# A change to a kernel

A Trainium2 kernel in raw Bass for eight cores. Each change is traced through the code before it is run; then its result is given, and at the end why.

## The inputs

From the reference program:

~~~python
kernel_name = 'mk_decoder_preln_d1_seqx_r8_67efe1'
~~~

The reference program's inputs, by name, type and shape, before any split over the cores:

~~~text
x: float32 [8, 256, 128]
ctx_1024: float32 [8, 256, 128]
mask_SxS2_ff0: float32 [256, 256]
L0_attn_qk_w: float32 [128, 256]
L0_attn_qk_b: float32 [256]
L0_attn_v_w: float32 [128, 128]
L0_attn_cproj_w: float32 [128, 128]
L0_attn_resid_gain: float32 [1, 16, 1, 1]
L0_attn_skip_gain: float32 [1, 16, 1, 1]
L0_attn_centre_gain: float32 [1, 16, 1, 1]
L0_xattn_qkv_base_w: float32 [384, 384]
L0_xattn_qkv_spline_w: float32 [384, 384, 8]
L0_xattn_qkv_scaler: float32 [384, 384]
L0_xattn_out_base_w: float32 [128, 128]
L0_xattn_out_spline_w: float32 [128, 128, 8]
L0_xattn_out_scaler: float32 [128, 128]
L0_ffn_w_gate: int32 [384, 128]
L0_ffn_w_up: int32 [384, 128]
L0_ffn_w_down: int32 [128, 384]
~~~

## The kernel

This version passes the check below. Parts that the changes do not touch are left out, as marked.

~~~python
from contextlib import ExitStack
import numpy as np
import concourse.bass as bass
from concourse import mybir
from concourse.alu_op_type import AluOpType as ALU
ACT = mybir.ActivationFunctionType
F32 = mybir.dt.float32
F32R = mybir.dt.float32r
BF16 = mybir.dt.bfloat16
I32 = mybir.dt.int32
AX = mybir.AxisListType
CORES, S, D, H = 8, 256, 128, 16
P = 128
NT = S // P
HD = D // H
HL = 4
HG = H // HL
FIRST_ADDED = 2
HALVES = 2
ROWS = P // HL
QROWS = 3 * HD
KROWS = QROWS + 2
NB = 8
KP = NB + 1
FT = 3
LEAST = -3.0e38
NEG = -1.0e30
EPS = 1e-5
H_GRID = 0.4
SCALE = 1.0 / float(np.sqrt(HD))
RSQRT_MAGIC = float(0x5F3759DF)
# ... lines 32 to 38 stand in the diff
    row = np.arange(P) % ROWS
    part = row // HD
    used = row < QROWS
    q_lo, k_lo = used & (part == 1), used & (part == 2)
    cols["q_direct"] = np.where(q_lo, SCALE, 0.0)
    cols["q_round"] = np.where(q_lo, -SCALE, SCALE)
    cols["k_direct"] = np.where(k_lo, 1.0, 0.0)
    cols["k_round"] = np.where(k_lo, -1.0, 1.0)
    cols["max_rows"] = np.where((row == QROWS) | (row == QROWS + 1), 1.0, 0.0)
# ... lines 48 to 53 stand in the diff
    causal = np.stack([np.where(q <= p, 0.0, NEG), np.where(q >= p, 0.0, NEG)], axis=1)
    sel = np.zeros((P, 4, P))
# ... lines 56 to 79 left out
COL, COLS, CAUSAL, SEL, ROPE, UNIFORM, BLOCKS = constants()
NCOL = COLS.shape[1]
class Event:
    def __init__(self, sem, per=1, unit=1):
        self.sem, self.per, self.unit = sem, per, unit
    def at(self, t, n=None):
        return (t * self.per + (self.per if n is None else n)) * self.unit
def build(nc, a, out):
    with ExitStack() as ctx:
        def sb(name, shape, dt=F32):
            return ctx.enter_context(nc.sbuf_tensor(name, shape, dt))
        def sem(name):
            return ctx.enter_context(nc.semaphore(name))
        def event(name, per=1, unit=1):
            return Event(sem(name), per, unit)
        def await_(eng, ev, t, n=None):
            eng.wait_ge(ev.sem, ev.at(t, n))
        banks = [ctx.enter_context(nc.psum_tensor(f"bank{n}", [P, 512], F32)) for n in range(8)]
# ... lines 98 to 100 left out
        def col(name):
            c = S + P + COL[name]
            return first[:, c:c + 1]
        bias_in = sb("bias_in", [2 * HG, 2 * P + HG * P])
        bias, blocks = bias_in[:, 0:2 * P], bias_in[:, 2 * P:]
# ... lines 106 to 109 left out
        uniform = sb("uniform", [P, NT, S])
        causal_f = sb("causal_f", [P, 2, P])
        ctx_t = sb("ctx_t", [P, S])
        scaler = sb("scaler", [P, 3, 3 * D])
        base = sb("base", [P, 3, 3 * D])
        spl = sb("spl", [P, 3, NB, 3 * D])
# ... lines 116 to 133 left out
        def kan_w(n, c):
            return spl[:, n, c] if c < NB else base[:, n]
# ... lines 136 to 138 left out
        ld = {n: sem("ld_" + n) for n in ("first", "bias", "stack", "attn", "uniform", "causal", "ctx", "scaler", "base",
                                          "sel", "rope", "mask_q", "mask_t", "out", "ffn")}
        ld_spl = [[sem(f"ld_spl{r}_{c}") for c in range(2)] for r in range(3)]
# ... lines 142 to 147 left out
        small_w = sem("small_w")
        sel_ready = sem("sel_ready")
# ... lines 150 to 156 stand in the diff
        ffn_ready = sem("ffn_ready")
        ones_set = sem("ones_set")
        def keep_clock(pe, n, bank):
            for _ in range(n):
                nc.tensor.matmul(bank[:], ident_b[:], causal_b[:, 0].unsqueeze(1).broadcast_to([P, HG, P]),
                                 start=True, stop=True, skip_group_check=True)
        def warm_up(pe, n, bank):
# ... lines 164 to 168 left out
        class Norm:
            def __init__(self, name, bank_of):
                self.bank_of = bank_of
                self.v = [sb(f"{name}_v{t}", [P, 15]) for t in range(NT)]
                self.xn = [sb(f"{name}_xn{t}", [P, D]) for t in range(NT)]
                self.xt = sb(f"{name}_xt", [P, NT, P])
                self.step = [sem(f"{name}_step{t}") for t in range(NT)]
                self.normed = event(name + "_normed")
                self.turned = event(name + "_turned")
                self.out = event(name + "_out")
# ... lines 179 to 224 left out
            def act(self, act, t):
                await_(act, self.turned, t)
                nc.scalar.activation(self.xt[:, t], self.bank_of[t][:, 0:P], ACT.Copy, scale=RSQRT_SCALE).then_inc(self.out.sem, 1)
# ... lines 228 to 263 left out
            def act_split_max(self, act, t, half):
                await_(act, self.m_turned, t, half + 1)
                nc.scalar.activation(self.max_hi[t][half][:], self.turned(t, half), ACT.Copy, scale=self.sign).then_inc(self.m_hi.sem, 1)
            def dve_split_max(self, dve, t, half):
                await_(dve, self.m_hi, t, half + 1)
                nc.vector.scalar_tensor_tensor(out=self.max_lo[t][half][:], in0=self.turned(t, half), scalar=self.sign,
                                               in1=self.max_hi[t][half][:].bitcast(F32), op0=ALU.mult, op1=ALU.subtract).then_inc(self.m_lo.sem, 1)
# ... lines 271 to 280 left out
            def dve_divide(self, dve, t):
                await_(dve, self.o_turned, t)
                o = self.out_banks[t][:].rearrange("p (l g r) -> p l g r", l=HL, g=HG)
                rsum = self.rsum[t][:].rearrange("p (l g) -> p l g", l=HL)
                nc.vector.reciprocal(rsum, o[:, :, :, HD]).then_inc(self.o_rsum.sem, 1)
                await_(dve, self.o_rsum, t)
                nc.vector.tensor_tensor(self.o_tok[t][:].rearrange("p (g l d) -> p l g d", g=HG, l=HL), o[:, :, :, 0:HD],
                                        rsum.unsqueeze(3).broadcast_to([P, HL, HG, HD]), ALU.mult).then_inc(self.o_norm.sem, 1)
# ... lines 289 to 296 left out
            def __init__(self, name, max_banks, score_banks, values_bank, turn_place, out_banks, flip_banks):
                super().__init__(name, 1.0, turn_place, out_banks, flip_banks)
                self.max_banks, self.score_banks, self.values_bank = max_banks, score_banks, values_bank
                self.maxed = [(0, 0, 0), (0, 1, 0), (1, 0, 0), (1, 0, 1), (1, 1, 0), (1, 1, 1)]
                self.s_ready = event(name + "_s_ready")
                self.s_max = event(name + "_s_max")
                self.e_ready = event(name + "_e_ready", 2)
                self.e_done = event(name + "_e_done", 2)
                self.pv = event(name + "_pv", 2)
                self.pv_out = event(name + "_pv_out")
# ... lines 307 to 338 left out
            def pe_turn_max(self, pe, t, half):
                if t or half:
                    pe.wait_ge(self.m_lo.sem, t * HALVES + half)
                pe.wait_ge(self.s_max.sem, 2 * (2 if half else 1) if t == 0 else 2 * (6 if half else 4))
                self.turn_max(t, half)
# ... lines 344 to 371 left out
            def act_exp(self, act, u):
                t, pair, kt = self.UNITS[u]
                done = {1: 1, 3: 3, 4: 5}.get(u, 0)
                for l in range(2):
                    await_(act, self.e_ready, u, l + 1)
                    if done or u == 5:
                        act.wait_ge(self.pv.sem, (done if u != 5 else 5) + l)
                    nc.scalar.activation(self.probs_of(t, 2 * pair + l, kt), self.bank_of(u, l)[:], ACT.Exp).then_inc(self.e_done.sem, 1)
# ... lines 380 to 392 left out
            def act_values(self, act, t):
                act.wait_ge(self.pv.sem, HL * (t + 1))
                nc.scalar.activation(self.o_lane[t][:].rearrange("p l q -> p (l q)"), self.values_bank[:], ACT.Copy).then_inc(self.pv_out.sem, 1)
            def pe_turn_out(self, pe, t):
                await_(pe, self.pv_out, t)
                self.turn_out(t)
        class CrossAttention(Attention):
# ... lines 400 to 440 left out
            def pe_turn_max(self, pe, t, half):
                if half:
                    await_(pe, self.m_lo, t, half)
                pe.wait_ge(self.s_max[t].sem, HL * self.PARTS // HALVES * (half + 1))
                self.turn_max(t, half)
# ... lines 446 to 482 left out
            def act_exp(self, act, t, lane):
                n = t * HL + lane
                await_(act, self.e_ready, t, lane + 1)
                if n >= 2:
                    act.wait_ge(self.pv.sem, n - 1)
                for kt in range(NT):
                    if self.added_by_dve(t, lane, kt):
                        await_(act, self.mask_added, n - FIRST_ADDED)
                    last = nc.scalar.activation(self.probs_of(lane, kt), self.bank_of(lane, kt)[:], ACT.Exp)
                last.then_inc(self.e_done.sem, 1)
            def pe_values(self, pe, t, lane):
# ... lines 494 to 499 left out
                for kt in range(NT):
                    for g in range(HG):
                        last = nc.tensor.matmul(banks[6][g * ROWS:(g + 1) * ROWS, 0:P], self.v_aug[:, kt, g * HL + lane, :],
# ... lines 503 to 505 left out
                last.then_inc(self.pv.sem, 1)
            def act_values(self, act, t, lane):
                await_(act, self.pv, t, lane + 1)
                nc.scalar.activation(self.o_lane[t][:, lane, :], banks[6][:, 0:P], ACT.Copy).then_inc(self.pv_out.sem, 1)
            def pe_turn_out(self, pe, t):
# ... lines 511 to 601 stand in the diff
        self_att = SelfAttention("self", [banks[0:2], banks[2:4]], [[banks[6:8]], [banks[0:2], banks[2:4]]], banks[5],
                                 [[(banks[4], (t * HALVES + half) * P) for half in range(HALVES)] for t in range(NT)],
# ... lines 604 to 612 stand in the diff
        projected = event("projected", 2)
        rounded = event("rounded", 2)
        v_done = event("v_done")
        centre_out = event("centre_out")
        extra = event("extra")
        extra_out = event("extra_out")
        self_proj = event("self_proj")
        x2_added = event("x2_added")
# ... lines 621 to 624 left out
        qk = sb("qk", [P, NT, 2 * P])
# ... lines 626 to 634 left out
        hi_done = event("hi_done")
# ... lines 636 to 647 stand in the diff
            return bank[:].rearrange("p (g t q) -> p t g q", g=HG // 2, t=NT)
        out_done = event("out_done")
        x3_added = event("x3_added")
        out_bank = [banks[7], banks[4]]
        h = [spl[:, 2, t].rearrange("p (f q) -> p f q", f=FT) for t in range(NT)]
# ... lines 653 to 661 left out
        with nc.Block() as block:
            @block.sync
            def _(sp):
                sp.dma_start(first[:], a["first"]).then_inc(ld["first"], 16)
                sp.dma_start(w_stack[:].rearrange("p s g r -> p (s g r)"), a["w_stack"]).then_inc(ld["stack"], 16)
                sp.dma_start(ctx_t[:], a["ctx_t"]).then_inc(ld["ctx"], 16)
                sp.dma_start(attn_w[:], a["attn_w"]).then_inc(ld["attn"], 16)
                sp.dma_start(causal_f[:].rearrange("p n q -> p (n q)"), a["causal"]).then_inc(ld["causal"], 16)
# ... lines 670 to 683 stand in the diff
                sp.dma_start(mask_t[:].rearrange("p t q -> p (t q)"), a["mask_t"]).then_inc(ld["mask_t"], 16)
                sp.dma_start(mask_q[:].rearrange("p t k -> p (t k)"), a["mask_q"]).then_inc(ld["mask_q"], 16)
                sp.dma_start(out_w[:].rearrange("p c o -> p (c o)"), a["out_w"]).then_inc(ld["out"], 16)
                sp.dma_start(ffn_i[:].rearrange("p n f -> p (n f)"), a["ffn"]).then_inc(ld["ffn"], 16)
# ... lines 688 to 695 left out
            def _(pool):
# ... lines 697 to 706 left out
                nc.gpsimd.tensor_tensor(bias_hl[:], bias_low[:], bias_hl[:].bitcast(F32), ALU.add).then_inc(bias_split, 1)
                nc.gpsimd.tensor_copy(ident_b[:], ident)
                nc.gpsimd.tensor_copy(ident_r[:], ident)
                pool.wait_ge(ld["causal"], 16)
                nc.gpsimd.tensor_copy(causal_b[:], causal_f[:]).then_inc(cast, 1)
                def scale(r, c, dst, done):
# ... lines 713 to 733 stand in the diff
                    scale(0, c, kan_w(0, c), kan_w_ready[0])
                nc.gpsimd.tensor_scalar(kan_w(0, NB), base[:, 0], 0.5, None, ALU.mult).then_inc(kan_w_ready[0], 1)
                pool.wait_ge(ld["sel"], 16)
                nc.gpsimd.memset(sel_r[:].bitcast(F32), 0.0).then_inc(sel_ready, 1)
                pool.wait_ge(sel_ready, 1)
                for g in range(HG):
                    at = slice(g * HG * HD, (g + 1) * HG * HD)
                    nc.gpsimd.tensor_copy(sel_r[at, :, g, :], sel_f[at]).then_inc(sel_ready, 1)
# ... lines 742 to 751 left out
            def _(act):
# ... lines 753 to 757 left out
                def round_stack(s, t):
                    await_(act, projected, t, s + 1)
                    nc.scalar.activation(hi_scaled[s][t].rearrange("p g q -> p (g q)"), stack_bank[s][t][:], ACT.Copy,
                                         scale=col(("q_round", "k_round")[s])).then_inc(rounded.sem, 1)
# ... lines 762 to 769 left out
                def qk_to_sbuf(t):
# ... lines 771 to 773 left out
                    nc.scalar.activation(qk[:, t], kan_bank[t][:, 0:2 * P], ACT.Copy).then_inc(kan_out.sem, 1)
                def v_to_sbuf(t):
                    await_(act, kan_v_done, t)
                    nc.scalar.activation(cross.v_aug[:, t, :, 0:HD], kan_v[t].rearrange("p (h d) -> p h d", d=HD), ACT.Copy).then_inc(cross.v_ready.sem, 1)
                def high(t):
                    await_(act, roped, t)
                    nc.scalar.activation(qk_hi[:, t], qk[:, t], ACT.Copy).then_inc(hi_done.sem, 1)
# ... lines 781 to 790 stand in the diff
                    await_(act, gate_done, t)
# ... lines 792 to 846 stand in the diff
                qk_to_sbuf(1)
                high(1)
                for half in range(2):
                    q_stack_out(half)
                v_to_sbuf(1)
                for half in range(HALVES):
                    cross.act_split_max(act, 0, half)
                cross.act_exp(act, 0, 0)
                cross.act_exp(act, 0, 1)
                cross.act_values(act, 0, 0)
                cross.act_split_max(act, 1, 0)
                cross.act_exp(act, 0, 2)
                cross.act_values(act, 0, 1)
                cross.act_exp(act, 0, 3)
                cross.act_values(act, 0, 2)
                cross.act_split_max(act, 1, 1)
                cross.act_exp(act, 1, 0)
                cross.act_values(act, 0, 3)
                cross.act_exp(act, 1, 1)
                cross.act_values(act, 1, 0)
                cross.act_flip_out(act, 0)
# ... lines 868 to 887 stand in the diff
                for t in range(NT):
                    gate(t)
            @block.tensor
            def _(pe):
# ... lines 892 to 896 left out
                def project(t):
                    pe.wait_ge(ld["stack"], 16)
                    await_(pe, norm1.out, t)
                    for s in range(2):
                        for g in range(HG):
                            last = nc.tensor.matmul(stack_bank[s][t][:, g * P:(g + 1) * P], w_stack[:, s, g, :], norm1.xt[:, t],
# ... lines 903 to 907 left out
                def extras():
# ... lines 909 to 911 left out
                    for t in range(NT):
                        o = extra_bank[:, t * P:(t + 1) * P]
                        nc.tensor.matmul(o, wv_skip[:], norm1.xt[:, t], start=True, stop=False)
                        for kt in range(t + 1):
                            last = nc.tensor.matmul(o, v_centre[:, kt, :], uniform[:, kt, t * P:(t + 1) * P],
# ... lines 917 to 941 left out
                def ctx_products(t, steps, **parts):
                    if t == 0 and steps[0] == 0:
                        await_(pe, self_att.m_lo, NT - 1)
                    elif t and steps[0] == 0:
                        await_(pe, self_att.pv_out, NT - 1)
                    kan(ctx_kan, 1, t, steps, **parts)
                def x_products(t, steps, **parts):
                    kan(x_kan, 0, t, steps, **parts)
# ... lines 950 to 974 left out
                def widen(n, t):
                    pe.wait_ge(ffn_ready, 1)
                    await_(pe, norm3.out, t)
                    bank, done = ((gate_bank[t], gate_done), (up_bank[t], up_done))[n]
                    for f in range(FT):
                        last = nc.tensor.matmul(bank[:, f * P:(f + 1) * P], ffn_w[:, n, f * P:(f + 1) * P], norm3.xt[:, t],
                                                start=True, stop=True)
                    last.then_inc(done.sem, 1)
                def down(t):
                    await_(pe, h_done, t)
                    for f in range(FT):
                        last = nc.tensor.matmul(down_bank[t][:, 0:D], h[t][:, f, :], ffn_w[:, 2, f * P:(f + 1) * P],
# ... lines 987 to 1003 left out
                self_att.pe_max(pe, 1)
# ... lines 1005 to 1061 stand in the diff
                    stack(half)
                pe.wait_ge(ld["mask_q"], 16)
# ... lines 1064 to 1066 left out
                cross.pe_masks(pe, 0, 1, [0])
# ... lines 1068 to 1139 left out
            def _(dve):
                def value_weights():
                    dve.wait_ge(ld["attn"], 16)
                    for n, dst in ((0, wv2[:, 0]), (1, wv2[:, 1]), (2, wv_skip[:])):
                        last = nc.vector.tensor_tensor(dst.rearrange("p (h d) -> p h d", d=HD), vw.rearrange("p (h d) -> p h d", d=HD),
                                                       gains[:, n, :].unsqueeze(2).broadcast_to([P, H, HD]), ALU.mult)
                    last.then_inc(small_w, 1)
                def stack_out(s, t):
                    await_(dve, rounded, t, s + 1)
                    att = self_att
                    dst, ready = ((att.q_stack, att.q_ready), (att.k_stack, att.k_ready))[s]
                    nc.vector.scalar_tensor_tensor(out=dst[:, t].rearrange("p g q -> p (g q)"), in0=stack_bank[s][t][:],
                                                   scalar=col(("q_direct", "k_direct")[s]),
                                                   in1=hi_scaled[s][t].rearrange("p g q -> p (g q)").bitcast(F32),
                                                   op0=ALU.mult, op1=ALU.add).then_inc(ready.sem, 1)
                def centre(t):
                    await_(dve, self_att.v_ready, t)
                    nc.vector.tensor_copy(v_centre[:, t], v_bank[t][:, D:2 * D]).then_inc(centre_out.sem, 1)
                def residual(t, done, bank, added):
# ... lines 1159 to 1168 stand in the diff
                    if shares_bank(t):
                        await_(dve, cross.v_ready, t)
                    nc.vector.tensor_tensor(qk_cos[:, t], kan_bank[t][:, 0:2 * P], cos[:, t], ALU.mult).then_inc(cos_done.sem, 1)
                    await_(dve, rotated, t)
                    nc.vector.tensor_tensor(qk[:, t], rot_bank[t][:, 0:2 * P], sin[:, t], ALU.mult).then_inc(sin_done.sem, 1)
                    await_(dve, cos_done, t)
                    await_(dve, sin_done, t)
                    nc.vector.tensor_tensor(qk[:, t], qk[:, t], qk_cos[:, t], ALU.add).then_inc(roped.sem, 1)
# ... lines 1177 to 1183 left out
                def gated(t):
                    await_(dve, silu_done, t)
                    await_(dve, up_done, t)
                    nc.vector.tensor_tensor(h[t].rearrange("p f q -> p (f q)"), h[t].rearrange("p f q -> p (f q)"), up_bank[t][:, 0:FT * P],
                                            ALU.mult).then_inc(h_done.sem, 1)
                nc.vector.memset(idle_in[:], 0.0).then_inc(idle_set, 1)
                dve.wait_ge(ld["first"], 16)
                norm1.dve(dve, range(NT))
# ... lines 1192 to 1198 stand in the diff
                stack_out(1, 1)
                self_att.dve_max(dve, 1, 0)
                self_att.dve_split_max(dve, 0, 0)
# ... lines 1202 to 1205 left out
                self_att.dve_split_max(dve, 0, 1)
# ... lines 1207 to 1210 left out
                self_att.dve_split_max(dve, 1, 0)
# ... lines 1212 to 1249 stand in the diff
                low(1)
                for half in range(2):
                    k_stack_out(half)
                dve.wait_ge(ld["mask_q"], 16)
# ... lines 1254 to 1268 left out
                cross.dve_split_max(dve, 1, 1)
                cross.dve_mask(dve, 1, 0)
                cross.dve_mask(dve, 1, 1)
                cross.dve_divide(dve, 0)
                cross.dve_mask(dve, 1, 2)
# ... lines 1274 to 1292 stand in the diff
                norm3.dve(dve, range(NT))
                for t in range(NT):
                    gated(t)
                for t in range(NT):
                    residual(t, down_done, down_bank[t], y_added)
def laid_out(inputs, core):
# ... lines 1299 to 1315 left out
    spline = pieces(heads(i["L0_xattn_qkv_spline_w"]))
# ... lines 1317 to 1322 left out
        "bias": np.concatenate([np.tile(stacked(i["L0_attn_qk_b"], True).reshape(2, HG, P).swapaxes(0, 1).reshape(HG, 2 * P), (2, 1)), BLOCKS], axis=1),
# ... lines 1324 to 1344 left out
~~~

## The check

Each version is built for the chip and then run in the instruction-level simulator with its race detector on. The run must end, and the outputs must be finite and agree with the reference within bounds. A version can fail by a data race, a semaphore race, a deadlock, NaN or inf, wrong values, a read of memory that it has not written, or a refusal by the build. The simulator fills memory that was never written with NaN and refuses most reads of bytes that still belong to an earlier tile.

## Change 1, to the kernel above

~~~diff
--- before.py
+++ after.py
@@ -32,7 +32,6 @@
 CUBIC = 3.0 / 8.0
 RSQRT_SCALE = -0.5 * CUBIC**3
 PLANE_ORDER = [k + n for k in range(NB // 2) for n in (0, NB // 2)]
-POOL_PLANES = 4
 def constants():
     p, q = np.arange(P)[:, None], np.arange(P)[None, :]
     cols = {}
@@ -48,6 +47,8 @@
     for k in range(4):
         cols[f"fold{k}"] = np.full(P, 1.5 - k)
     cols["minus2"] = np.full(P, -2.0)
+    cols["plus2"] = np.full(P, 2.0)
+    cols["plus1"] = np.full(P, 1.0)
     cols["bias_round"] = np.where(np.arange(P) < HG, 1.0, -1.0)
     cols["bias_direct"] = np.where(np.arange(P) < HG, 0.0, 1.0)
     blocks = np.tile(np.repeat(np.eye(HG), P, axis=1), (2, 1))
@@ -150,7 +151,6 @@
         mask_ready = sem("mask_ready")
         ctx_scaled = sem("ctx_scaled")
         ctx_v_scaled = sem("ctx_v_scaled")
-        ctx_v_scaled_dve = sem("ctx_v_scaled_dve")
         base_summed = sem("base_summed")
         kan_w_ready = [sem(f"kan_w_ready{n}") for n in range(2)]
         out_w_ready = sem("out_w_ready")
@@ -511,91 +511,71 @@
                 await_(pe, self.pv_out, t)
                 self.turn_out(t)
         class Splines:
-            GROUPS = 2
-            IN = 4 // GROUPS
-            def __init__(self, name, source, ready, temps=None, planes=None):
+            def __init__(self, name, source, ready, groups, squares, temps=None, planes=None):
                 self.source, self.ready_in = source, ready
-                self.temps = temps or [[[sb(f"{name}_{n}{t}_{i}", [P, self.IN, P]) for i in range(self.GROUPS)] for t in range(NT)]
-                                       for n in ("u", "near", "far", "near2", "far2")]
+                self.groups, self.per = groups, 4 // groups
+                self.squares = squares
+                self.u, self.far, self.near = temps or [[sb(f"{name}_{n}{t}", [P, 4, P]) for t in range(NT)] for n in ("u", "far", "near")]
                 self.planes = planes or [sb(f"{name}_planes{t}", [P, KP, P]) for t in range(NT)]
-                self.u, self.near, self.far, self.near2, self.far2 = self.temps
-                self.folded = event(name + "_folded", self.GROUPS)
-                self.distance = event(name + "_distance", self.GROUPS)
-                self.clipped = event(name + "_clipped", self.GROUPS)
-                self.squared = event(name + "_squared", 2 * self.GROUPS)
-                self.cubed = event(name + "_cubed", self.GROUPS)
-                self.basis = event(name + "_basis", self.GROUPS)
+                self.folded = event(name + "_folded", groups)
+                self.distance = event(name + "_distance", groups)
+                self.clipped = event(name + "_clipped", 2 * groups)
+                self.squared = event(name + "_squared", 2 * groups)
+                self.cubed = event(name + "_cubed", 2 * groups)
+                self.basis = event(name + "_basis", groups)
                 self.tanh_out = event(name + "_tanh_out")
                 self.silu = event(name + "_silu")
                 self.masked = event(name + "_masked", NB)
-                self.order = PLANE_ORDER + [NB]
+                self.order = [k + n for k in range(NB // 2) for n in (0, NB // 2)] + [NB]
+            def at(self, i):
+                return slice(i * self.per, (i + 1) * self.per)
             def act_tanh(self, act, t):
                 act.wait_ge(*self.ready_in(t))
                 nc.scalar.activation(self.planes[t][:, NB], self.source(t), ACT.Tanh, scale=0.5).then_inc(self.tanh_out.sem, 1)
             def act_fold(self, act, t, i):
                 act.wait_ge(*self.ready_in(t))
-                u = self.u[t][i]
-                for n in range(self.IN):
-                    last = nc.scalar.activation(u[:, n], self.source(t), ACT.Abs, bias=col(f"fold{i * self.IN + n}"), scale=1.0 / H_GRID)
+                for k in range(4)[self.at(i)]:
+                    last = nc.scalar.activation(self.u[t][:, k], self.source(t), ACT.Abs, bias=col(f"fold{k}"), scale=1.0 / H_GRID)
                 last.then_inc(self.folded.sem, 1)
             def act_distance(self, act, t, i):
-                u = self.u[t][i]
+                u = self.u[t][:, self.at(i)]
                 await_(act, self.folded, t, i + 1)
-                nc.scalar.activation(u[:], u[:], ACT.Abs, bias=col("minus2")).then_inc(self.distance.sem, 1)
-            def dve_clip(self, dve, t, i):
-                await_(dve, self.distance, t, i + 1)
-                u = self.u[t][i]
-                nc.vector.tensor_scalar(self.far[t][i][:], u[:], 2.0, 2.0, ALU.min, ALU.subtract)
-                nc.vector.tensor_scalar(self.near[t][i][:], u[:], 1.0, 1.0, ALU.min, ALU.subtract).then_inc(self.clipped.sem, 1)
+                nc.scalar.activation(u, u, ACT.Abs, bias=col("minus2")).then_inc(self.distance.sem, 1)
+            def act_clip(self, act, t, i):
+                u = self.u[t][:, self.at(i)]
+                await_(act, self.distance, t, i + 1)
+                for buf, reach in ((self.far, "plus2"), (self.near, "plus1")):
+                    nc.scalar.activation(buf[t][:, self.at(i)], u, ACT.Relu, bias=col(reach), scale=-1.0).then_inc(self.clipped.sem, 1)
             def act_square(self, act, t, i):
-                await_(act, self.clipped, t, i + 1)
-                for src, dst in ((self.far, self.far2), (self.near, self.near2)):
-                    nc.scalar.activation(dst[t][i][:], src[t][i][:], ACT.Square).then_inc(self.squared.sem, 1)
+                for n, buf in enumerate((self.far, self.near)):
+                    await_(act, self.clipped, t, 2 * i + n + 1)
+                    nc.scalar.activation(self.squares(t, i)[n], buf[t][:, self.at(i)], ACT.Square).then_inc(self.squared.sem, 1)
             def dve_silu(self, dve, t):
                 await_(dve, self.tanh_out, t)
                 nc.vector.scalar_tensor_tensor(out=self.planes[t][:, NB], in0=self.planes[t][:, NB], scalar=1.0, in1=self.source(t),
                                                op0=ALU.add, op1=ALU.mult).then_inc(self.silu.sem, 1)
             def dve_cubes(self, dve, t, i):
-                far, near, u = self.far[t][i], self.near[t][i], self.u[t][i]
+                far, near = self.far[t][:, self.at(i)], self.near[t][:, self.at(i)]
+                far2, near2 = self.squares(t, i)
                 await_(dve, self.squared, t, 2 * i + 1)
-                nc.vector.scalar_tensor_tensor(out=far[:], in0=far[:], scalar=-1.0 / 6.0, in1=self.far2[t][i][:],
-                                               op0=ALU.mult, op1=ALU.mult)
+                nc.vector.scalar_tensor_tensor(out=far, in0=far2, scalar=1.0 / 6.0, in1=far, op0=ALU.mult, op1=ALU.mult).then_inc(self.cubed.sem, 1)
                 await_(dve, self.squared, t, 2 * i + 2)
-                nc.vector.scalar_tensor_tensor(out=near[:], in0=near[:], scalar=-4.0 / 6.0, in1=self.near2[t][i][:],
-                                               op0=ALU.mult, op1=ALU.mult).then_inc(self.cubed.sem, 1)
+                nc.vector.scalar_tensor_tensor(out=near2, in0=near2, scalar=4.0 / 6.0, in1=near, op0=ALU.mult, op1=ALU.mult).then_inc(self.cubed.sem, 1)
             def dve_basis(self, dve, t, i):
-                far, near, u = self.far[t][i], self.near[t][i], self.u[t][i]
-                await_(dve, self.cubed, t, i + 1)
-                nc.vector.tensor_tensor(u[:], far[:], near[:], ALU.subtract).then_inc(self.basis.sem, 1)
+                far = self.far[t][:, self.at(i)]
+                basis, cube = self.squares(t, i)
+                await_(dve, self.cubed, t, 2 * i + 2)
+                nc.vector.tensor_tensor(basis, far, cube, ALU.subtract).then_inc(self.basis.sem, 1)
                 await_(dve, self.basis, t, i + 1)
-                for n in range(self.IN):
-                    k = i * self.IN + n
+                for n, k in enumerate(range(4)[self.at(i)]):
                     for plane, side in ((k, ALU.is_lt), (k + 4, ALU.is_ge)):
                         nc.vector.scalar_tensor_tensor(out=self.planes[t][:, plane], in0=self.source(t), scalar=H_GRID * (k - 1.5),
-                                                       in1=u[:, n], op0=side, op1=ALU.mult).then_inc(self.masked.sem, 1)
+                                                       in1=basis[:, n], op0=side, op1=ALU.mult).then_inc(self.masked.sem, 1)
             def pe_wait(self, pe, t, n):
                 if n < NB:
                     await_(pe, self.masked, t, n + 1)
                 else:
                     await_(pe, self.silu, t)
-            def act_first(self, act, t):
-                self.act_fold(act, t, 0)
-                self.act_distance(act, t, 0)
-                self.act_fold(act, t, 1)
-            def act_second(self, act, t):
-                self.act_square(act, t, 0)
-                self.act_distance(act, t, 1)
-                self.act_square(act, t, 1)
-                self.act_tanh(act, t)
-            def dve_first(self, dve, t):
-                self.dve_clip(dve, t, 0)
-                self.dve_cubes(dve, t, 0)
-            def dve_second(self, dve, t):
-                self.dve_clip(dve, t, 1)
-                self.dve_basis(dve, t, 0)
-                self.dve_cubes(dve, t, 1)
-                self.dve_basis(dve, t, 1)
-                self.dve_silu(dve, t)
         norm1 = Norm("norm1", [banks[6], banks[7]])
         norm2 = Norm("norm2", [banks[0], banks[1]])
         norm3 = Norm("norm3", [banks[7], banks[5]])
@@ -604,9 +584,18 @@
                                  [banks[5], banks[1]], [banks[5], banks[1]])
         cross = CrossAttention("cross", banks[2:6], [[(banks[6 + t], half * P) for half in range(HALVES)] for t in range(NT)],
                                [banks[7], banks[2]], [banks[7], banks[3]])
-        ctx_kan = Splines("ctx_kan", lambda t: ctx_t[:, t * P:(t + 1) * P], lambda t: (ld["ctx"], 16))
-        x_kan = Splines("x_kan", lambda t: norm2.xt[:, t], lambda t: (norm2.out.sem, t + 1), temps=ctx_kan.temps)
-        out_kan = Splines("out_kan", lambda t: cross.o_feat[:, t], lambda t: (cross.flipped_out.sem, t + 1), temps=ctx_kan.temps, planes=ctx_kan.planes)
+        def in_banks(far2, near2):
+            return lambda t, i: (far2[:].rearrange("p (k q) -> p k q", k=4), near2[:].rearrange("p (k q) -> p k q", k=4))
+        def beside(bank):
+            halves = [bank_[:].rearrange("p (n k q) -> p n k q", n=2, k=2) for bank_ in bank]
+            return lambda t, i: (halves[i][:, 0], halves[i][:, 1])
+        def in_planes(planes):
+            return lambda t, i: (planes[t][:, 2 * i:2 * i + 2], planes[t][:, 4 + 2 * i:6 + 2 * i])
+        ctx_kan = Splines("ctx_kan", lambda t: ctx_t[:, t * P:(t + 1) * P], lambda t: (ld["ctx"], 16), 1, in_banks(banks[6], banks[7]))
+        x_kan = Splines("x_kan", lambda t: norm2.xt[:, t], lambda t: (norm2.out.sem, t + 1), 2, beside(banks[6:8]),
+                        temps=(ctx_kan.u, ctx_kan.far, ctx_kan.near))
+        out_kan = Splines("out_kan", lambda t: cross.o_feat[:, t], lambda t: (cross.flipped_out.sem, t + 1), 2, in_planes(x_kan.planes),
+                          temps=(ctx_kan.u, ctx_kan.far, ctx_kan.near), planes=ctx_kan.planes)
         hi_scaled = [[stack[:, t] for t in range(NT)] for stack in (cross.q_stack, cross.k_stack)]
         v_centre = sb("v_centre", [P, NT, D])
         extra_t = sb("extra_t", [P, NT, P])
@@ -636,12 +625,12 @@
         lo_done = event("lo_done")
         stacked = event("stacked", 2)
         kan_bank = [banks[4], banks[5]]
-        kan_v = [banks[4][:, 2 * P:3 * P], banks[6][:, 0:P]]
+        kan_v = [banks[4][:, 2 * P:3 * P], banks[2][:, 0:P]]
         kan_v_done = event("kan_v_done")
         def shares_bank(t):
             return t == 0
-        rot_bank = [banks[7], banks[7]]
-        cross_stack_bank = [[banks[1], banks[3]], [banks[0], banks[2]]]
+        rot_bank = [banks[3], banks[3]]
+        cross_stack_bank = [[banks[6], banks[7]], [banks[0], banks[1]]]
         def half_blocks(half):
             return slice(half * HG // 2, (half + 1) * HG // 2)
         def by_block(bank):
@@ -670,14 +659,13 @@
                 sp.dma_start(scaler[:].rearrange("p r o -> p (r o)"), a["scaler"]).then_inc(ld["scaler"], 16)
                 def load_splines(r, c):
                     sp.dma_start(spl[:, r, c * 4:c * 4 + 4].rearrange("p c o -> p (c o)"), a["spline"][:, r, c]).then_inc(ld_spl[r][c], 16)
-                for c in range(2):
-                    load_splines(1, c)
+                load_splines(1, 0)
                 self_att.sp_place_max(sp, 0, 0)
                 self_att.sp_place_max(sp, 0, 1)
                 sp.dma_start(base[:].rearrange("p r o -> p (r o)"), a["base"]).then_inc(ld["base"], 16)
-                for c in range(2):
-                    load_splines(0, c)
+                load_splines(0, 0)
                 self_att.sp_place_max(sp, 1, 0)
+                load_splines(0, 1)
                 self_att.sp_place_max(sp, 1, 1)
                 sp.dma_start(sel_f[:].rearrange("p n r -> p (n r)"), a["sel"]).then_inc(ld["sel"], 16)
                 sp.dma_start(rope_c[:], a["rope"]).then_inc(ld["rope"], 16)
@@ -713,21 +701,14 @@
                     pool.wait_ge(ld_spl[r][c // 4], 16)
                     nc.gpsimd.tensor_tensor(dst, spl[:, r, c], scaler[:, r], ALU.mult).then_inc(done, 1)
                 pool.wait_ge(ld["scaler"], 16)
-                for c in PLANE_ORDER[:POOL_PLANES]:
+                for i, c in enumerate(PLANE_ORDER):
                     scale(1, c, kan_w(1, c), ctx_scaled)
-                for i, c in enumerate(PLANE_ORDER[:POOL_PLANES]):
                     scale(2, c, spl[:, 2, c], ctx_v_scaled)
                     pool.wait_ge(ctx_scaled, i + 1)
                     pool.wait_ge(ctx_v_scaled, i + 1)
                     nc.gpsimd.tensor_tensor(kan_w(1, c), kan_w(1, c), spl[:, 2, c], ALU.add).then_inc(kan_w_ready[1], 1)
-                for c in PLANE_ORDER[POOL_PLANES:]:
-                    scale(1, c, kan_w(1, c), ctx_scaled)
                 pool.wait_ge(ld["base"], 16)
                 nc.gpsimd.tensor_tensor(base[:, 1], base[:, 1], base[:, 2], ALU.add).then_inc(base_summed, 1)
-                for i, c in enumerate(PLANE_ORDER[POOL_PLANES:]):
-                    pool.wait_ge(ctx_scaled, POOL_PLANES + i + 1)
-                    pool.wait_ge(ctx_v_scaled_dve, i + 1)
-                    nc.gpsimd.tensor_tensor(kan_w(1, c), kan_w(1, c), spl[:, 2, c], ALU.add).then_inc(kan_w_ready[1], 1)
                 pool.wait_ge(base_summed, 1)
                 nc.gpsimd.tensor_scalar(kan_w(1, NB), base[:, 1], 0.5, None, ALU.mult).then_inc(kan_w_ready[1], 1)
                 for c in PLANE_ORDER:
@@ -781,10 +762,8 @@
                 def q_stack_out(half):
                     await_(act, stacked, half, 2)
                     nc.scalar.activation(cross.q_stack[:, :, half_blocks(half), :], by_block(cross_stack_bank[0][half]), ACT.Copy).then_inc(cross.q_ready.sem, 1)
-                def load_value_side():
-                    act.dma_start(uniform[:].rearrange("p t q -> p (t q)"), a["uniform"]).then_inc(ld["uniform"], 16)
-                    for c in range(2):
-                        act.dma_start(spl[:, 2, c * 4:c * 4 + 4].rearrange("p c o -> p (c o)"), a["spline"][:, 2, c]).then_inc(ld_spl[2][c], 16)
+                def load_splines(r, c):
+                    act.dma_start(spl[:, r, c * 4:c * 4 + 4].rearrange("p c o -> p (c o)"), a["spline"][:, r, c]).then_inc(ld_spl[r][c], 16)
                 def bring_silu():
                     nc.scalar.activation(silu_table[:], col("minus2"), ACT.Silu)
                 def gate(t):
@@ -792,55 +771,67 @@
                     nc.scalar.activation(h[t].rearrange("p f q -> p (f q)"), gate_bank[t][:, 0:FT * P], ACT.Silu).then_inc(silu_done.sem, 1)
                 act.dma_start(bias_in[:], a["bias"]).then_inc(ld["bias"], 16)
                 bias_high()
-                load_value_side()
                 for t in range(NT):
                     norm1.act(act, t)
-                ctx_kan.act_fold(act, 0, 0)
+                act.dma_start(uniform[:].rearrange("p t q -> p (t q)"), a["uniform"]).then_inc(ld["uniform"], 16)
+                load_splines(2, 0)
                 for s in range(2):
                     round_stack(s, 0)
-                ctx_kan.act_distance(act, 0, 0)
+                load_splines(1, 1)
                 for s in range(2):
                     round_stack(s, 1)
-                ctx_kan.act_fold(act, 0, 1)
+                load_splines(2, 1)
+                ctx_kan.act_fold(act, 0, 0)
                 for t in range(NT):
                     values_out(t)
                 self_att.act_split_max(act, 0, 0)
-                ctx_kan.act_distance(act, 0, 1)
-                ctx_kan.act_square(act, 0, 0)
+                ctx_kan.act_distance(act, 0, 0)
+                ctx_kan.act_clip(act, 0, 0)
                 self_att.act_split_max(act, 0, 1)
+                self_att.act_exp(act, 0)
                 extra_to_sbuf()
                 ctx_kan.act_tanh(act, 0)
-                self_att.act_exp(act, 0)
                 self_att.act_split_max(act, 1, 0)
-                ctx_kan.act_square(act, 0, 1)
                 self_att.act_exp(act, 1)
+                await_(act, self_att.e_done, 1)
+                ctx_kan.act_square(act, 0, 0)
+                self_att.act_values(act, 0)
+                self_att.act_split_max(act, 1, 1)
                 ctx_kan.act_fold(act, 1, 0)
                 ctx_kan.act_distance(act, 1, 0)
-                self_att.act_split_max(act, 1, 1)
-                self_att.act_values(act, 0)
-                ctx_kan.act_fold(act, 1, 1)
-                ctx_kan.act_distance(act, 1, 1)
                 self_att.act_exp(act, 2)
                 self_att.act_flip_out(act, 0)
                 self_att.act_exp(act, 3)
-                ctx_kan.act_tanh(act, 1)
+                ctx_kan.act_clip(act, 1, 0)
                 self_att.act_exp(act, 4)
                 self_att.act_exp(act, 5)
+                norm2.act(act, 0)
+                act.wait_ge(ctx_kan.masked.sem, NB)
                 ctx_kan.act_square(act, 1, 0)
                 self_att.act_values(act, 1)
-                norm2.act(act, 0)
-                ctx_kan.act_square(act, 1, 1)
+                ctx_kan.act_tanh(act, 1)
+                x_kan.act_fold(act, 0, 0)
                 self_att.act_flip_out(act, 1)
-                x_kan.act_fold(act, 0, 0)
-                x_kan.act_distance(act, 0, 0)
                 x_kan.act_fold(act, 0, 1)
-                x_kan.act_distance(act, 0, 1)
-                x_kan.act_square(act, 0, 0)
-                x_kan.act_square(act, 0, 1)
+                for i in range(2):
+                    x_kan.act_distance(act, 0, i)
+                for i in range(2):
+                    x_kan.act_clip(act, 0, i)
+                act.wait_ge(ctx_kan.masked.sem, 2 * NB)
+                for i in range(2):
+                    x_kan.act_square(act, 0, i)
                 x_kan.act_tanh(act, 0)
                 norm2.act(act, 1)
-                x_kan.act_first(act, 1)
-                x_kan.act_second(act, 1)
+                for i in range(2):
+                    x_kan.act_fold(act, 1, i)
+                for i in range(2):
+                    x_kan.act_distance(act, 1, i)
+                for i in range(2):
+                    x_kan.act_clip(act, 1, i)
+                for i in range(2):
+                    act.wait_ge(x_kan.masked.sem, 4 * (i + 1))
+                    x_kan.act_square(act, 1, i)
+                x_kan.act_tanh(act, 1)
                 qk_to_sbuf(0)
                 v_to_sbuf(0)
                 high(0)
@@ -868,20 +859,24 @@
                 cross.act_exp(act, 1, 2)
                 out_kan.act_fold(act, 0, 0)
                 out_kan.act_distance(act, 0, 0)
+                out_kan.act_clip(act, 0, 0)
                 cross.act_values(act, 1, 1)
                 cross.act_exp(act, 1, 3)
+                out_kan.act_square(act, 0, 0)
                 cross.act_values(act, 1, 2)
-                out_kan.act_square(act, 0, 0)
+                out_kan.act_fold(act, 0, 1)
                 cross.act_values(act, 1, 3)
-                out_kan.act_fold(act, 0, 1)
                 out_kan.act_distance(act, 0, 1)
+                out_kan.act_clip(act, 0, 1)
+                out_kan.act_square(act, 0, 1)
                 out_kan.act_tanh(act, 0)
-                out_kan.act_square(act, 0, 1)
                 cross.act_flip_out(act, 1)
-                out_kan.act_fold(act, 1, 0)
-                out_kan.act_distance(act, 1, 0)
-                out_kan.act_fold(act, 1, 1)
-                out_kan.act_second(act, 1)
+                for i in range(2):
+                    out_kan.act_fold(act, 1, i)
+                    out_kan.act_distance(act, 1, i)
+                    out_kan.act_clip(act, 1, i)
+                    out_kan.act_square(act, 1, i)
+                out_kan.act_tanh(act, 1)
                 bring_silu()
                 for t in range(NT):
                     norm3.act(act, t)
@@ -1005,57 +1000,52 @@
                 self_att.pe_turn_max(pe, 0, 0)
                 self_att.pe_max(pe, 2)
                 warm_up(pe, 2, banks[5])
-                extras()
                 self_att.pe_turn_max(pe, 0, 1)
                 self_att.pe_max(pe, 3)
-                await_(pe, centre_out, NT - 1)
+                extras()
                 self_att.pe_masks(pe, 0)
                 self_att.pe_scores(pe, 0)
                 self_att.pe_max(pe, 4)
                 self_att.pe_turn_max(pe, 1, 0)
-                await_(pe, extra_out, 0)
-                self_att.pe_values(pe, 0, 0)
                 self_att.pe_masks(pe, 1)
                 self_att.pe_scores(pe, 1)
                 self_att.pe_max(pe, 5)
+                await_(pe, extra_out, 0)
+                self_att.pe_values(pe, 0, 0)
+                self_att.pe_turn_max(pe, 1, 1)
+                self_att.pe_masks(pe, 2)
                 self_att.pe_values(pe, 0, 1)
-                self_att.pe_turn_max(pe, 1, 1)
-                self_att.pe_turn_out(pe, 0)
-                self_att.pe_masks(pe, 2)
                 self_att.pe_scores(pe, 2)
                 self_att.pe_masks(pe, 3)
                 self_att.pe_scores(pe, 3)
+                self_att.pe_turn_out(pe, 0)
                 self_att.pe_flip(pe, 0)
-                ctx_products(0, range(0, 1))
                 project_out(0)
-                await_(pe, x2_added, 0)
-                self_att.pe_values(pe, 1, 0)
                 self_att.pe_masks(pe, 4)
                 self_att.pe_scores(pe, 4)
                 self_att.pe_masks(pe, 5)
                 self_att.pe_scores(pe, 5)
+                ctx_products(0, range(0, 1))
+                await_(pe, x2_added, 0)
+                self_att.pe_values(pe, 1, 0)
+                self_att.pe_values(pe, 1, 1)
                 ctx_products(0, range(1, 2))
-                self_att.pe_values(pe, 1, 1)
-                ctx_products(0, range(2, 4))
                 await_(pe, self_att.e_done, 5)
                 norm2.pe(pe, 0)
                 self_att.pe_turn_out(pe, 1)
-                ctx_products(0, range(4, 6))
+                ctx_products(0, range(2, 4))
                 self_att.pe_flip(pe, 1)
-                ctx_products(0, range(6, 7))
                 project_out(1)
-                ctx_products(0, range(7, 9))
-                ctx_products(1, range(0, 6), v=False)
+                ctx_products(0, range(4, 7))
                 await_(pe, x2_added, 1)
                 norm2.pe(pe, 1)
-                ctx_products(1, range(6, 9), v=False)
+                ctx_products(0, range(7, 9))
+                ctx_products(1, range(0, 9))
                 x_products(0, range(0, 9))
-                x_products(1, range(0, 3), v=False)
+                x_products(1, range(0, 4), v=False)
                 rotate(0)
-                x_products(1, range(3, 9), v=False)
-                ctx_products(1, range(0, 6), qk=False)
+                x_products(1, range(4, 9), v=False)
                 rotate(1)
-                ctx_products(1, range(6, 9), qk=False)
                 x_products(1, range(0, 9), qk=False)
                 keep_clock(pe, 2, banks[0])
                 for half in range(2):
@@ -1159,10 +1149,6 @@
                     await_(dve, done, t)
                     nc.vector.tensor_tensor(x[:, t], x[:, t], bank[:, 0:D], ALU.add).then_inc(added.sem, 1)
                     await_(dve, added, t)
-                def ctx_weights(c):
-                    dve.wait_ge(ld["scaler"], 16)
-                    dve.wait_ge(ld_spl[2][c // 4], 16)
-                    nc.vector.tensor_tensor(spl[:, 2, c], spl[:, 2, c], scaler[:, 2], ALU.mult).then_inc(ctx_v_scaled_dve, 1)
                 def rope(t):
                     dve.wait_ge(ld["rope"], 16)
                     await_(dve, kan_out, t)
@@ -1192,7 +1178,6 @@
                 value_weights()
                 for s in range(2):
                     stack_out(s, 0)
-                ctx_kan.dve_clip(dve, 0, 0)
                 stack_out(0, 1)
                 for l in range(2):
                     self_att.dve_max(dve, 0, l)
@@ -1212,38 +1197,24 @@
                 self_att.dve_max(dve, 4, 1)
                 for l in range(2):
                     self_att.dve_max(dve, 5, l)
-                ctx_kan.dve_clip(dve, 0, 1)
+                self_att.dve_split_max(dve, 1, 1)
                 ctx_kan.dve_cubes(dve, 0, 0)
-                self_att.dve_split_max(dve, 1, 1)
+                self_att.dve_divide(dve, 0)
                 ctx_kan.dve_basis(dve, 0, 0)
-                self_att.dve_divide(dve, 0)
-                ctx_kan.dve_cubes(dve, 0, 1)
-                ctx_kan.dve_clip(dve, 1, 0)
                 residual(0, self_proj, proj_bank[0], x2_added)
-                ctx_kan.dve_basis(dve, 0, 1)
+                norm2.dve(dve, [0])
                 ctx_kan.dve_silu(dve, 0)
-                norm2.dve(dve, [0])
-                ctx_kan.dve_clip(dve, 1, 1)
-                for c in PLANE_ORDER[POOL_PLANES:]:
-                    ctx_weights(c)
+                ctx_kan.dve_cubes(dve, 1, 0)
                 self_att.dve_divide(dve, 1)
-                ctx_kan.dve_cubes(dve, 1, 0)
                 ctx_kan.dve_basis(dve, 1, 0)
-                ctx_kan.dve_cubes(dve, 1, 1)
-                ctx_kan.dve_basis(dve, 1, 1)
-                ctx_kan.dve_silu(dve, 1)
                 residual(1, self_proj, proj_bank[1], x2_added)
                 norm2.dve(dve, [1])
-                x_kan.dve_clip(dve, 0, 0)
-                x_kan.dve_clip(dve, 0, 1)
-                x_kan.dve_cubes(dve, 0, 0)
-                x_kan.dve_basis(dve, 0, 0)
-                x_kan.dve_cubes(dve, 0, 1)
-                x_kan.dve_clip(dve, 1, 0)
-                x_kan.dve_basis(dve, 0, 1)
-                x_kan.dve_silu(dve, 0)
-                x_kan.dve_cubes(dve, 1, 0)
-                x_kan.dve_second(dve, 1)
+                ctx_kan.dve_silu(dve, 1)
+                for t in range(NT):
+                    for i in range(2):
+                        x_kan.dve_cubes(dve, t, i)
+                        x_kan.dve_basis(dve, t, i)
+                    x_kan.dve_silu(dve, t)
                 rope(0)
                 low(0)
                 rope(1)
@@ -1274,19 +1245,16 @@
                 dve.wait_ge(ld["ffn"], 16)
                 nc.vector.tensor_scalar(ffn_w[:], ffn_i[:], float(np.float32(1.0 / 127.0)), None, ALU.mult).then_inc(ffn_ready, 1)
                 cross.dve_mask(dve, 1, 3)
-                out_kan.dve_first(dve, 0)
+                out_kan.dve_cubes(dve, 0, 0)
                 out_kan.dve_basis(dve, 0, 0)
-                out_kan.dve_clip(dve, 0, 1)
                 cross.dve_divide(dve, 1)
                 out_kan.dve_cubes(dve, 0, 1)
                 out_kan.dve_basis(dve, 0, 1)
-                out_kan.dve_clip(dve, 1, 0)
                 out_kan.dve_silu(dve, 0)
                 out_kan.dve_cubes(dve, 1, 0)
-                out_kan.dve_clip(dve, 1, 1)
                 out_kan.dve_basis(dve, 1, 0)
+                residual(0, out_done, out_bank[0], x3_added)
                 out_kan.dve_cubes(dve, 1, 1)
-                residual(0, out_done, out_bank[0], x3_added)
                 out_kan.dve_basis(dve, 1, 1)
                 out_kan.dve_silu(dve, 1)
                 residual(1, out_done, out_bank[1], x3_added)
~~~

### Trace

**Step 1. Inventory, in diff order.**
- Constants: `POOL_PLANES` goes; columns `plus2` and `plus1` arrive.
- Semaphores: `ctx_v_scaled_dve` goes.
- `Splines`: takes `groups` and `squares`; temps become `u`, `far`, `near` of `[P,4,P]`. Clipping moves to ACT as `Relu`. Squares go where `squares(t, i)` says. `clipped` and `cubed` count 2 per group.
- Instances: ctx_kan squares in banks 6 and 7, x_kan beside each other in banks 6 and 7, out_kan in `x_kan.planes`.
- Banks: `kan_v[1]` 6→2, `rot_bank` 7→3, `cross_stack_bank` becomes 6,7 and 0,1.
- Loads: `spl` pieces are split between SP and ACT queues.
- Pool: scales and sums all eight planes of region 2 itself.
- ACT, PE and DVE orders are redone; DVE loses `dve_clip` and `ctx_weights`.

**Step 2. Arithmetic.** Formerly `far = min(u,2)-2`, with cube factor -1/6. Now `Relu(-u+2) = max(2-u,0)` with +1/6, the same value. Near uses `plus1` and 4/6, also the same. `dve_basis` still subtracts the near cube from the far cube. The columns come through `COL`, and `NCOL = COLS.shape[1]` follows the growth. The values agree.

**Step 3. Leftover names.** Is `POOL_PLANES` or `ctx_v_scaled_dve` still used? The Pool loop now runs over `PLANE_ORDER` with waits `ctx_scaled >= i+1` and `ctx_v_scaled >= i+1`. For i=0 the count is 1 and for i=7 it is 8, each incremented by that trip's `scale`. The DVE loop calling `ctx_weights` is gone too. The names and counts close.

**Step 4. Loads.** Region 1 piece 0 is on SP and piece 1 on ACT. Region 2 pieces 0 and 1 are on ACT. Region 0 pieces 0 and 1 are on SP. All six reach 16 once. ACT issues `load_splines(1, 1)` after `round_stack(s, 0)`, which needs only `projected`. Pool waits for it and nothing printed before it on ACT waits for these weights.

**Step 5. Operand legality.** In the cubes, `in0` is a square (PSUM) and `in1` is `far` or `near` (SBUF). In the basis, `in0` is `far` in SBUF and `in1` is the cube in PSUM. The masks take an SBUF source and a PSUM basis. Each instruction has one PSUM tensor input, and PSUM writes are F32, so the Trainium skill's page on PSUM is satisfied. GpSimd touches no PSUM here.

**Step 6. ctx_kan in banks 6 and 7, t=0.** These banks hold scores of units 0 and 1. ACT does `await_(act, self_att.e_done, 1)`, which is value 4, so all four exps have finished before the square. `in_banks` puts far2 in bank 6 and near2 in bank 7. DVE starts on bank 6 at `squared` = 1 while ACT writes bank 7: different banks. At `squared` = 2 ACT has left both. This placement is sound.

**Step 7. ctx_kan, t=1.** `act.wait_ge(ctx_kan.masked.sem, NB)` is 8, so all t=0 masks that read bank 6 are complete. Then the same two-bank pattern follows. `x_kan.act_clip` at t=0 overwrites `far[0]`; the same wait also covers its DVE readers.

**Step 8. x_kan entry into the banks.** `act.wait_ge(ctx_kan.masked.sem, 2 * NB)` is 16, so DVE has left banks 6 and 7 of ctx_kan. This also covers `far[1]` before t=1 clips. Entry is ordered.

**Step 9. x_kan within one group.** `beside(banks[6:8])` splits one bank: `halves[i][:, 0]` is columns 0 to 255 of bank 6+i, and `halves[i][:, 1]` is columns 256 to 511 of the same bank. For t=0, i=0 ACT runs:
- wait `clipped` 1, Square into bank 6 columns 0-255, `squared` becomes 1;
- wait `clipped` 2, Square into bank 6 columns 256-511, `squared` becomes 2.

DVE runs `await_(dve, self.squared, t, 2 * i + 1)`, value 1, then reads `far2` in bank 6. Does anything hold the second Square until that read is over, or hold the read until the second Square is over? `clipped` 2 was reached earlier, by ACT itself. The DVE wait for `squared` 2 comes only after the far cube. Nothing orders an ACT write and a DVE read of one bank across all 128 partitions. The Trainium skill's PSUM page says two engines in the same bank and quadrant collide even at disjoint columns.

**Step 10. Can other order hide it?** DVE's preceding work is `norm2.dve(dve, [1])` and `ctx_kan.dve_silu(dve, 1)`. Neither waits for x_kan's second Square. For t=0, i=1 the pair is on bank 7 with `squared` 3 and 4, the same form. For t=1 ACT waits `masked >= 4` for bank 6, clearing the earlier group; then `squared` 5 releases DVE while the Square leading to 6 writes bank 6. The unordered pair occurs in all four groups.

**Step 11. Does surrounding code treat banks as the unit?** `rope` waits for `cross.v_ready` `if shares_bank(t)`, although `kan_v[0]` and the q/k columns of bank 4 are disjoint and both sides only read. `pe_turn_max` waits for `m_lo` before another quarter of bank 4. This agrees with Step 9.

**Step 12. Deadlock over the new waits.** Exp 4 needs `pv` 5 and 6, from `pe_values(pe, 1, 0)`. That follows `x2_added` 0, which follows `project_out(0)` and DVE's `residual(0)`. Before it DVE needs `squared` of ctx t=0, issued by ACT after exp 1. Exp 1 needs `pe_values(0, 0)` and so `extra_out`, which ACT gives before exp 1. `norm2.act(act, 0)` needs `norm2.pe(pe, 0)` after e_done 5, and exps 4 and 5 precede it on ACT. DVE's `divide(1)` waits for `act_values(act, 1)`, after a square needing only masks already issued. No cycle shows.

**Step 13. Other bank moves.** Bank 2 for `kan_v[1]` is first written after `self_att.pv_out`, past e_done 5. Its reader `v_to_sbuf(1)` runs after `q_stack_out`, and cross attention later uses `banks[2:6]`; whether PE waits for that reader is in left-out lines. `rotate`'s waits on bank 3 are also left out. `cross_stack_bank[0]` reuses 6 and 7 after `rope`, behind x_kan's masks on DVE. out_kan squares lie in SBUF planes, so no bank is involved.

**Step 14. Weighing.** Arithmetic, counts, loads and progress hold on the printed lines. The fault met first is the unordered ACT Square and DVE far cube in one bank, present in every x_kan group. The bank 2 reuse is later and only possible. The forecast is a PSUM bank conflict, reported as a data race.

Verdict before the run: it fails with a data race (chance of passing: 17 in 100).

### Result

The version failed with a data race.

~~~text
PsumBankConflict: PSUM bank conflict (core 0): DVE READ(bank6) and the earlier Activation WRITE(bank6) both use PSUM bank 6, partitions 0-31, and nothing orders them: the earlier instruction is Activation instruction #69 and engine DVE is only synchronized with Activation instructions through #68.
Prior Instruction I-360 : ACT Activation wait:S[x_kan_clipped]>=2 out=[dt.float32@bank6_set+256:[[512, 128], [1, 256]]] in=[dt.float32@ctx_kan_near0_set:[[512, 128], [1, 256]], 0, 1, 0] func=ActivationFunctionType.Square  update:S[x_kan_squared]++1
Current Instruction I-1650 : DVE TensorScalarPtr wait:S[x_kan_squared]>=1 out=[dt.float32@ctx_kan_far0_set:[[512, 128], [1, 256]]] in=[dt.float32@bank6_set:[[512, 128], [1, 256]], 0.16666666666666666, dt.float32@ctx_kan_far0_set:[[512, 128], [1, 256]]] op0=AluOpType.mult reverse0=False op1=AluOpType.mult reverse1=False apply_transpose=False is_tensor_scalar_addr=False is_scalar_tensor_tensor=True is_tensor_tensor_scan=False negate_second_output=False  update:S[x_kan_cubed]++1
~~~

## Trying a fix

Step 9 found this fault. `x_kan_clipped` >= 2 marks group 0's near Square, writing `bank6` from column 256; I-1650 is its far cube, released at `x_kan_squared` >= 1. A repair must make every first cube wait for both Squares, leaving `beside` one bank per group.

~~~diff
--- before.py
+++ after.py
@@ -558,7 +558,6 @@
                 far, near = self.far[t][:, self.at(i)], self.near[t][:, self.at(i)]
                 far2, near2 = self.squares(t, i)
-                await_(dve, self.squared, t, 2 * i + 1)
+                await_(dve, self.squared, t, 2 * i + 2)
                 nc.vector.scalar_tensor_tensor(out=far, in0=far2, scalar=1.0 / 6.0, in1=far, op0=ALU.mult, op1=ALU.mult).then_inc(self.cubed.sem, 1)
-                await_(dve, self.squared, t, 2 * i + 2)
                 nc.vector.scalar_tensor_tensor(out=near2, in0=near2, scalar=4.0 / 6.0, in1=near, op0=ALU.mult, op1=ALU.mult).then_inc(self.cubed.sem, 1)
             def dve_basis(self, dve, t, i):
~~~

The far cube now follows both Squares of its group, and the next Square in that bank already waits for `masked`. ACT issues both Squares without waiting for the cubes, so no cycle arises, and the counts of `squared` and `cubed` stay the same. The remaining risk is a second fault that the first one hid, chiefly the reuse of bank 2 after `kan_v[1]`, whose waits are left out. A pass is more likely than not. Chance of passing: 77 in 100.

The patched version failed with a data race.

~~~text
PsumBankConflict: PSUM bank conflict (core 0): PE WRITE(bank2) and the earlier Activation READ(bank2) both use PSUM bank 2, partitions 0-31, and nothing orders them: the earlier instruction is Activation instruction #96 and engine PE is only synchronized with Activation instructions through #95. Two engines may not access one 2048-byte PSUM bank within the same 32-partition quadrant at the same time, reads included and whether or not their bytes overlap (here partitions 0-127 on Activation and 0-127 on PE): the bank is one single-ported RAM per partition and the hardware does not arbitrate. On trn2 the NEFF runs to completion and NRT reports TRAINIUM_NC_ERROR_TYPE_PSUM_COLLISION (NRT_EXEC_COMPLETED_WITH_ERR, code 1004), a colliding read can return corrupted data and a colliding Activation or DVE write is mostly dropped; measured for every pairing of a PE write, an Activation read or write and a DVE read or write in one block, clean across quadrants and across banks. Order the two with a semaphore wait, or put them on different banks. (neuron-cc's scheduler fences such pairs, in a pas
~~~

### A second try, on top of the first

The bank 6 conflict no longer appears; the message now shows a second fault, which Step 13 had left open. An Activation read of bank 2, instruction #96, is unordered with a PE write there; PE follows Activation only through #95. The message is cut before the two instructions. Change 1 moved `kan_v[1]` to `banks[2][:, 0:P]`, read by `v_to_sbuf(1)` directly after both `q_stack_out` calls, so #96 is likely that read and #95 the second `q_stack_out`. Cross attention owns `banks[2:6]`, and its masks, likely the PE write, come after maxima that need `q_stack` but not `v_aug`. The change also took `cross_stack_bank` off bank 2. A repair has to hold PE until `cross.v_ready` is 2 before cross attention starts; the place after `stack(half)` covers every later bank 2 write and keeps the new bank plan.

~~~diff
--- before.py
+++ after.py
@@ -1050,4 +1050,5 @@
                 for half in range(2):
                     stack(half)
+                await_(pe, cross.v_ready, NT - 1)
                 pe.wait_ge(ld["mask_q"], 16)
                 pe.wait_ge(mask_ready, 2)
~~~

`v_to_sbuf(1)` increments `cross.v_ready` to 2 when its read of bank 2 ends, and PE waits for that before cross attention. ACT reaches it after `kan_v_done` and `stacked`, both given by PE work issued earlier, so no cycle should form. The risks are left-out increments of `v_ready`, a bank 2 write inside left-out `stack`, and a third fault in the bank moves or in out_kan. These weigh less than the direct fit to the message. Chance of passing: 80 in 100.

The patched version passed the check.

The run confirms that the two waits remove both reported conflicts; the patched version was not run on a chip. They cure the faults but add order: "must make every first cube wait for both Squares" is false, since only x_kan puts both in one bank. ctx_kan loses the overlap of its far cube with the second Square, and out_kan, with squares in SBUF, loses it too. The second try guessed PE's bank 2 write from left-out lines. Its "has to hold PE" "before cross attention starts" is also too strict: only PE's first later write to bank 2 has to follow `v_to_sbuf(1)`, and the patch holds all of PE's work after `stack(half)`.

## Why change 1 failed

Two engines may not use one PSUM bank and quadrant at once, even at disjoint columns or when both only read. The messages and the Trainium skill's PSUM page give this rule. Before change 1 the squares lay in the SBUF buffers `far2` and `near2`, so the first fault had no bank to meet in.

The second fault is the same rule between ACT and PE: a bank may be rewritten only behind its last reader, and PE's knowledge of ACT ended one instruction before that reader. Before change 1 `kan_v[1]` lay in bank 6, and bank 2 held a K stack, `cross_stack_bank[1][1]`, which PE likely waited to see copied out before its maxima; those waits are left out.

A chip could be harmed too. In x_kan ACT runs the second Square while value 1 releases DVE, so overlap is likely. The page reports `PSUM_COLLISION`, status 1004 and mostly wrong data for a colliding read. Not run on a chip.

The trace in hindsight. Step 9 decided the first fault, and Step 10 rightly found it in all four x_kan groups. The recount gives the same values: `e_done` 4, `masked` 8 and 16, `squared` 5 and 6 for t=1, `pv` 5 and 6.

Step 5 is false for out_kan: its squares and bases lie in SBUF, so its cubes, basis and masks take no PSUM tensor input. They are still legal. Step 6 rested on left-out lines for "scores of units 0 and 1", since `UNITS` and `bank_of` are not printed. Step 13 asked whether PE waits for `v_to_sbuf(1)` before it reuses bank 2. The second run, with the pass once PE waited for that read, showed that it does not, so what Step 14 weighed as "only possible" was a real fault behind the first. With PE waiting for `cross.v_ready` 2, the patched version met no conflict there or in the other bank moves.

To carry over. When intermediate results move from SBUF into halves of one PSUM bank, check that a consumer on another engine waits for the producer's last write to that bank, not only for the half it reads, or that the producer's later write waits for the consumer's read. When a result moves to another bank, check that the bank's next writer waits for the result's last reader.
